# A change to a kernel

A Trainium2 kernel in raw Bass. Each change is traced through the code before it is run; then its result is given, and at the end why.

## The inputs

The reference program's inputs, by name, type and shape:

~~~text
x: float32 [8, 512, 256]
condB_zX: float32 [8]
condB_zY: float32 [8]
condB_zR: float32 [8]
itok_B_0_2: int32 [8]
L0_ffn_router_weight: float32 [256, 8]
L0_ffn_gate_up_proj: float32 [8, 256, 512]
L0_ffn_gate_up_proj_bias: float32 [8, 512]
L0_ffn_down_proj: float32 [8, 256, 256]
L0_ffn_down_proj_bias: float32 [8, 256]
L1_cond_W1: float32 [256, 64]
L1_cond_b1: float32 [64]
L1_cond_v: float32 [64]
L1_ffn_kernel: bfloat16 [256, 256]
L1_ffn_input_scale: float32 [1]
L1_ffn_kernel_scale: float32 [1]
L1_ffn_bias: bfloat16 [256]
~~~

## The kernel

This version passes the check below. Parts that the changes do not touch are left out, as marked.

~~~python
from contextlib import ExitStack
import concourse.bass as bass
from concourse import mybir
ALU = mybir.AluOpType
ACT = mybir.ActivationFunctionType
AX = mybir.AxisListType
F32 = mybir.dt.float32
F32R = mybir.dt.float32r
BF16 = mybir.dt.bfloat16
I32 = mybir.dt.int32
U32 = mybir.dt.uint32
P = 128
ALPHA, LIMIT = 1.702, 7.0
NEG = -1.0e30
EXPONENT_BITS = 0x7F800000
FP8_LEAST_NORMAL = 2.0 ** -6
FP8_GRID = 1.5 * 2.0 ** 20
ROW_BIG = 1.0e6
def later(n, s, k, unroll, count):
    if isinstance(n, int) and n == count - 1:
        return None
    return n + 1, (s + 1) % unroll, k + (1 if s == unroll - 1 else 0)
def steps_peeled(eng, count, unroll, step):
    last = count // unroll - 1
    for n in range(2 * unroll):
        step(n, n % unroll, n // unroll)
    with eng.Fori(2, last) as k:
        for s in range(unroll):
            step(k * unroll + s, s, k)
    for s in range(unroll):
        step(last * unroll + s, s, last)
    return last
def ds(i, n=1):
    return bass.ds(i, n)
def wait_count(eng, semaphore, count):
    if not isinstance(count, int) or count > 0:
        eng.wait_ge(semaphore, count)
def wait_alone(eng, semaphore, count, passed, passed_count):
    eng.wait_ge(passed, passed_count)
    eng.wait_ge(semaphore, count)
def steps(eng, count, unroll, step):
    for n in range(2 * unroll):
        step(n, n % unroll, n // unroll)
    with eng.Fori(2, count // unroll) as k:
        for s in range(unroll):
            step(k * unroll + s, s, k)
def earlier(n, s, k, back, unroll):
    if isinstance(n, int) and n < back:
        return None
    return n - back, (s - back) % unroll, k - (1 if s < back else 0)
def adaln_ffn_kernel(nc, x, zx, zy, zr, kinds, router_w, gate_up_w, gate_up_b, down_w, down_b,
                     w1, b1, v, ffn_k, in_scale, k_scale, ffn_b, out):
    B, S, H = x.shape
    E = router_w.shape[1]
    I = down_w.shape[1]
    A = w1.shape[1]
    F = ffn_k.shape[1]
    GU = 2 * I
    TB = S // P
    NT = B * TB
    KH, KI = H // P, I // P
    assert B == E and H == I == F == 256 and TB == 4 and B % 2 == 0
    UNROLL = 4
    MOST = (2 * B * S - E) // P + E
    NB = -(-MOST // UNROLL) * UNROLL
    T = B * S
    GT = 8
    MW = 2 * S - P
# ... lines 69 to 72 left out
    u_rows = nc.dram_tensor("u_rows", [T, H], F32).ap()
    y_rows = nc.dram_tensor("y_rows", [2 * T, H], F32).ap()
    u_v = u_rows.rearrange("(b t p) h -> b p t h", p=P, t=TB)
    y_v = y_rows.rearrange("(c b t p) h -> c b p t h", p=P, t=TB, b=B)
    score_rows = nc.dram_tensor("score_rows", [B, S], F32).ap()
    max_rows = nc.dram_tensor("max_rows", [B, S], F32).ap()
    with ExitStack() as ctx:
        def sem(name):
            return ctx.enter_context(nc.semaphore(name))
        def memory(scope):
            return lambda name, shape, dt=F32: scope.enter_context(nc.sbuf_tensor(name, shape, dt))
        bank = [ctx.enter_context(nc.psum_tensor(f"bank{i}", [P, 512], F32)) for i in range(8)]
        sb = memory(ctx)
        X = sb("X", [P, NT, H + 1])
        tok_w = sb("tok_w", [P, 2, NT])
        ident = sb("ident", [P, P])
        with ExitStack() as ab:
# ... lines 90 to 96 left out
            ones2 = sb("ones2", [2, P], F32R)
            block_expert = sb("block_expert", [1, NB], I32)
            slot_src = sb("slot_src", [P, NB], U32)
            slot_dst = sb("slot_dst", [P, NB], U32)
# ... lines 101 to 253 left out
        rowT_psum = sem("rowT_psum")
        rowT_hi_ready = sem("rowT_hi_ready")
        rowT_lo_ready = sem("rowT_lo_ready")
        gu_psum = sem("gu_psum")
        gate_ready = sem("gate_ready")
        up_ready = sem("up_ready")
        tanh_ready = sem("tanh_ready")
        glu_ready = sem("glu_ready")
        act_ready = sem("act_ready")
        actT_psum = sem("actT_psum")
        actT_hi_ready = sem("actT_hi_ready")
        actT_lo_ready = sem("actT_lo_ready")
        down_psum = sem("down_psum")
        outs_ready = sem("outs_ready")
        outs_stored = [sem(f"outs_stored{i}") for i in range(UNROLL)]
        c_loaded = sem("c_loaded")
# ... lines 270 to 305 left out
        ZX, ZY, ZR, ZRN, SLOPE = range(5)
# ... lines 307 to 313 left out
        X_DMAS, W_DMAS, BIAS_DMAS, PLACE_DMAS = 5, 2, 2, 6
        N_CONST_A = 12
        N_Z = 9
        C_DMAS = 9
        GROUPS = 2 * NT // GT
        block = ctx.enter_context(nc.Block())
        @block.sync
        def _(sp):
# ... lines 322 to 326 left out
            def load(n, s, k):
                sp.dma_start(X[:, ds(n * TB, TB), 0:H],
                             x_v[ds(n)].rearrange("b p t h -> (b p) t h")).then_inc(x_loaded[s], 16)
                wait_count(sp, lap_ready, 2 * (n - 1))
                for row, tiles, first in ((0, slice(0, 1), 1), (0, slice(1, TB), P - 1),
                                          (1, slice(0, TB - 1), P), (1, slice(TB - 1, TB), S - 2)):
                    count = tiles.stop - tiles.start
                    sp.dma_start(halo[row:row + 1, s, tiles, :],
                                 x[ds(n), first:first + 1 + P * (count - 1):P, :]).then_inc(x_loaded[s], 16)
                wait_count(sp, raw_used, 2 * n)
                sp.dma_start(raw_gu[:], gate_up_v[ds(n)].rearrange("e p k f -> (e p) k f")).then_inc(w_loaded, 16)
                sp.dma_start(raw_dn[:], down_v[ds(n)].rearrange("e p k h -> (e p) k h")).then_inc(w_loaded, 16)
            steps(sp, B, 2, load)
            sp.wait_ge(bias_step, 5)
            for half in range(2):
                for two in range(2):
                    part = E * GU // P // 2
                    sp.dma_start(gu_bias[half:half + 1, two].bitcast(F32).rearrange("r e i -> r (e i)"),
                                 flat_gb[:, half, two * part:(two + 1) * part].bitcast(F32)
                                 ).then_inc(bias_placed, 16)
                sp.dma_start(dn_bias[half:half + 1].bitcast(F32).rearrange("r e i -> r (e i)"),
# ... lines 348 to 360 left out
            def load_y(n, s, k):
                wait_count(sp, mixed, n - 1)
                for c in range(2):
                    sp.dma_start(picks[:, s, c], y_v[c, ds(n)].rearrange("b p t h -> (b p) t h")).then_inc(y_loaded[s], 16)
                if (last := earlier(n, s, k, 1, 2)) is not None:
                    keep(*last)
            def keep(n, s, k):
                sp.wait_ge(xT_psum, 2 * n + 2)
                sp.dma_start(X[:, ds(n * TB, TB), 0:H], mix[:, s]).then_inc(mixed_kept[s], 16)
                sp.wait_ge(row_ready, n + 1)
                sp.dma_start(score_rows[ds(n), :], score_row[0:1, s, :]).then_inc(row_stored[s], 16)
# ... lines 372 to 379 left out
            def spread_max(n, s, k):
                wait_count(sp, expo_ready, TB * (n - 1))
                sp.dma_start(neg_max[:, s, :],
                             max_rows[ds(n), :].rearrange("b s -> (b s)").partition_broadcast(P)).then_inc(max_loaded[s], 16)
            steps(sp, B, 2, spread_max)
        @block.gpsimd
        def _(pool):
# ... lines 387 to 406 left out
            def step_a(n, s, k):
                pool.wait_ge(x_loaded[s], 16 * X_DMAS * (k + 1))
                wait_count(pool, u_ready, n - 1)
                xn = X[:, ds(n * TB, TB), :]
                pool.tensor_tensor(pair[:, s, :, 1:H - 1], xn[:, :, 0:H - 2], xn[:, :, 2:H],
                                   ALU.add).then_inc(pair_ready, 1)
                pool.tensor_tensor(pair[:, s, :, 0:H:H - 1], xn[:, :, 1:H - 1:H - 3], xn[:, :, 1:H - 1:H - 3],
                                   ALU.add).then_inc(pair_ready, 1)
                pool.wait_ge(hi_ready, 2 * n + 2)
                pool.tensor_tensor(dn_lo[:, ds(n)].rearrange("p e k h -> p (e k) h"), raw_dn[:],
                                   dn_hi[:, ds(n)].bitcast(F32).rearrange("p e k h -> p (e k) h"),
                                   ALU.subtract).then_inc(raw_used, 1)
# ... lines 419 to 428 left out
            AHEAD = 2 * UNROLL
            for n in range(NB + AHEAD):
# ... lines 431 to 438 left out
                if m >= 0:
                    pool.wait_ge(outs_ready, m + 1)
                    pool.indirect_dma_start(
                        out=y_rows, out_offset=bass.IndirectOffsetOnAxis(ap=slot_dst[:, m:m + 1], axis=0),
                        in_=outs[:, m % UNROLL, :], in_offset=None, bounds_check=2 * T - 1,
                        oob_is_err=False).then_inc(outs_stored[m % UNROLL], 16)
            for s in range(UNROLL):
                pool.wait_ge(outs_stored[s], 16 * (NB // UNROLL))
# ... lines 447 to 455 left out
                               pattern=[[-1, P]], channel_multiplier=1).then_inc(tables, 1)
            def step_c(n, s, k):
                if (last := earlier(n, s, k, 1, 2)) is not None:
                    add_bias(*last)
                pool.wait_ge(grid_ready, n + 1)
                pool.tensor_tensor(scaled[:], scaled[:], grid[:], ALU.add).then_inc(lifted, 1)
                pool.wait_ge(lifted, n + 1)
                wait_count(pool, quantT_psum, n)
                pool.tensor_tensor(quant[:], scaled[:], grid[:], ALU.subtract).then_inc(quant_ready, 1)
            def add_bias(n, s, k):
                pool.wait_ge(ffn_ready, 2 * n + 2)
                wait_count(pool, result_ready, n)
                pool.tensor_tensor(ffn_sum[:], ffn[:], bias_f[:].unsqueeze(1).broadcast_to([P, TB, F]),
                                   ALU.add).then_inc(ffn_sum_ready, 1)
            steps(pool, B, 2, step_c)
            add_bias(B - 1, 1, 0)
        @block.scalar
        def _(a):
            def step_a(n, s, k):
                a.wait_ge(w_loaded, 16 * W_DMAS * (n + 1))
                a.activation(gu_hi[:, ds(n)].rearrange("p e k (two i) -> p (e k) two i", two=2),
                             raw_gu[:].rearrange("p k (i two) -> p k two i", two=2), ACT.Copy).then_inc(hi_ready, 1)
                a.activation(dn_hi[:, ds(n)].rearrange("p e k h -> p (e k) h"), raw_dn[:],
                             ACT.Copy).then_inc(hi_ready, 1)
                a.wait_ge(u_ready, n + 1)
                a.dma_start(u_v[ds(n)].rearrange("b p t h -> (b p) t h"), flow[:, s]).then_inc(u_kept[s], 16)
                transposed(n)
            def transposed(n):
                wait_count(a, logitsT_psum, n)
                for half in range(KH):
                    a.wait_ge(uT_psum, 2 * n + half + 1)
                    a.activation(uT[:, half], uT_bank[half][:], ACT.Copy).then_inc(uT_ready, 1)
                a.wait_ge(logitsT_psum, n + 1)
                wait_count(a, logits_psum, n)
                a.activation(logitsT[:], logitT_bank, ACT.Copy).then_inc(logitsT_ready, 1)
            steps(a, B, 2, step_a)
            a.wait_ge(gap_ready, 1)
            a.activation(odds[:, 1], odds[:, 0], ACT.Exp).then_inc(odds_ready, 1)
            a.wait_ge(slots_ready, 2)
            def rows_rounded(n, s, k):
                d = s % 2
                a.wait_ge(rowT_psum, n + 1)
                wait_count(a, gu_psum, n - 1)
                a.activation(rowT_hi[:, d], bank[2 + d][:, 0:KH * P].rearrange("p (k n) -> p k n", k=KH),
                             ACT.Copy).then_inc(rowT_hi_ready, 1)
            def step_b(n, s, k):
                if (last := earlier(n, s, k, 2, UNROLL)) is not None:
                    transposed_act(*last)
                if (after := later(n, s, k, UNROLL, NB)) is not None:
                    rows_rounded(*after)
                if (last := earlier(n, s, k, 3, UNROLL)) is not None:
                    finish_down(*last)
                activate(n, s, k)
            def activate(n, s, k):
                a.wait_ge(gate_ready, n + 1)
                wait_count(a, act_ready, n - 1)
                a.activation(tanh[:, s % 2], gate[:, s % 2], ACT.Tanh, scale=ALPHA).then_inc(tanh_ready, 1)
            def transposed_act(n, s, k):
                a.wait_ge(actT_psum, n + 1)
                wait_count(a, down_psum, n - 1)
                a.activation(actT_hi[:, s % 2],
                             bank[4 + s % 2][:, 0:KI * P].rearrange("p (k n) -> p k n", k=KI),
                             ACT.Copy).then_inc(actT_hi_ready, 1)
            def finish_down(n, s, k):
                a.wait_ge(down_psum, n + 1)
                if not (isinstance(n, int) and n < UNROLL):
                    a.wait_ge(outs_stored[s], 16 * k)
                a.activation(outs[:, s, :], bank[6 + s % 2][:, 0:H], ACT.Copy).then_inc(outs_ready, 1)
            rows_rounded(0, 0, 0)
            K = steps_peeled(a, NB, UNROLL, step_b)
            transposed_act(NB - 2, UNROLL - 2, K)
            finish_down(NB - 3, UNROLL - 3, K)
            finish_down(NB - 2, UNROLL - 2, K)
            transposed_act(NB - 1, UNROLL - 1, K)
            finish_down(NB - 1, UNROLL - 1, K)
            a.wait_ge(c_loaded, 16 * C_DMAS)
            def scores_of(n, s, k):
                for half in range(KH):
                    a.wait_ge(xT_psum, 2 * n + half + 1)
                    wait_count(a, hidden_psum, n)
                    a.activation(xT[:, half], bank[half][:], ACT.Copy).then_inc(xT_ready, 1)
                a.wait_ge(hidden_psum, n + 1)
                wait_count(a, score_psum, n)
                a.activation(hidden[:], bank[2][0:A, :], ACT.Tanh, bias=b1_sb[:, 0:1]).then_inc(hidden_ready, 1)
            steps(a, B, 2, scores_of)
            def pool_of(n, s, k):
                for l in range(TB):
                    a.wait_ge(expo_ready, TB * n + l + 1)
                    wait_count(a, pool_psum, TB * (n - 1))
                    a.activation(probs[:, s, l], expo[:, l % 2], ACT.Exp,
                                 bias=score_col[:, l, ds(n)]).then_inc(probs_ready, 1)
                if (last := earlier(n, s, k, 1, 2)) is not None:
                    finish(*last)
                if (last := earlier(n, s, k, 2, 2)) is not None:
                    store(*last)
            def finish(n, s, k):
                a.wait_ge(quantT_psum, n + 1)
                wait_count(a, ffn_psum, 2 * n)
                a.activation(quantT[:], bank[4][:].bitcast(BF16).rearrange("p (k n) -> p k n", k=KH),
                             ACT.Copy).then_inc(quantT_ready, 1)
                wait_count(a, ffn_sum_ready, n)
                for g in range(2):
                    a.wait_ge(ffn_psum, 2 * n + g + 1)
                    a.activation(ffn[:, 2 * g:2 * g + 2, :], bank[5 + g][:].rearrange("p (t f) -> p t f", f=F),
                                 ACT.Copy, scale=scales[:, 2:3]).then_inc(ffn_ready, 1)
            def store(n, s, k):
                a.wait_ge(result_ready, n + 1)
                a.dma_start(out_v[ds(n)].rearrange("b p t h -> (b p) t h"), result[:, s]).then_inc(result_stored[s], 16)
# ... lines 564 to 570 left out
        def _(pe):
            def step_a(n, s, k):
# ... lines 573 to 577 left out
                for g in range(2):
                    pe.matmul(lap[g][:], diff_n[:, s], X[:, ds(n * TB + 2 * g, 2), 0:H], start=True, stop=False)
                    pe.matmul(lap[g][:], edge_n[:, s], halo[:, s, 2 * g:2 * g + 2, :], start=False,
                              stop=True).then_inc(lap_ready, 1)
                if (last := earlier(n, s, k, 2, 2)) is not None:
                    logits_transposed(*last)
                if (last := earlier(n, s, k, 1, 2)) is not None:
                    route(*last)
            def route(n, s, k):
                pe.wait_ge(u_ready, n + 1)
                wait_count(pe, uT_ready, 2 * n)
                for half in range(KH):
                    for t in range(TB):
                        mm = pe.transpose(uT_bank[half][:, t * P:(t + 1) * P],
                                          flow[:, s, t, half * P:(half + 1) * P], ident[:])
                    mm.then_inc(uT_psum, 1)
                pe.wait_ge(uT_ready, 2 * n + 2)
                wait_count(pe, logitsT_ready, n)
                for half in range(KH):
                    mm = pe.matmul(logitT_bank, router_sb[:, half, :], uT[:, half, :],
                                   start=(half == 0), stop=(half == KH - 1))
                mm.then_inc(logitsT_psum, 1)
            def logits_transposed(n, s, k):
                for t in range(TB):
                    mm = pe.transpose(logit_bank[:, t, :], logitsT[:, t * P:(t + 1) * P], ident[0:E, 0:E])
                mm.then_inc(logits_psum, 1)
            pe.wait_ge(pool_const, N_CONST_A)
            pe.wait_ge(router_loaded, 16)
            steps(pe, B, 2, step_a)
            pe.wait_ge(logitsT_ready, B - 1)
            pe.wait_ge(logits_ready, B - 2)
            logits_transposed(B - 2, 0, 0)
            route(B - 1, 1, 0)
            pe.wait_ge(logitsT_ready, B)
            pe.wait_ge(logits_ready, B - 1)
            logits_transposed(B - 1, 1, 0)
            pe.wait_ge(picked_ready, 1)
            pe.matmul(rank_bank, above[:], picked[:], start=True, stop=True)
            pe.matmul(total_bank, ones_b[:], picked[:], start=True, stop=True).then_inc(ranks_ready, 1)
            for g in range(GROUPS):
                pe.wait_ge(is_q_ready, g + 1)
                pe.wait_ge(is_b_ready, 2 * g + 2)
                pe.wait_ge(is_b_tile, g + 1)
                for j in range(GT):
                    mm = pe.matmul(turn_bank, is_q[:, g % 2, j, :], is_b_of[:, g % 2, j],
                                   start=(g == 0 and j == 0), stop=(g == GROUPS - 1 and j == GT - 1))
                mm.then_inc(turned, 1)
            def rows_transposed(n, s, k):
                pe.wait_ge(rows_loaded[s], 16 * (k + 1))
                wait_count(pe, rowT_lo_ready, n - 1)
                for half in range(KH):
                    mm = pe.transpose(bank[2 + s % 2][:, half * P:(half + 1) * P],
                                      rows[:, s, half * P:(half + 1) * P], ident[:])
                mm.then_inc(rowT_psum, 1)
            def split_product(acc, hi, lo, w_hi, w_lo, bias, expert, parts):
                pe.matmul(acc, ones2[:], bias, start=True, stop=False)
                for part in range(parts):
                    for left, right in ((hi, w_hi), (hi, w_lo), (lo, w_hi)):
                        mm = pe.matmul(acc, left[:, part, :],
                                       right[:, ds(expert), part, :].rearrange("p e f -> p (e f)"),
                                       start=False, stop=(part == parts - 1 and left is lo))
                return mm
            def gate_up(n, s, k):
                d = s % 2
                expert = pe.value_load(block_expert[0:1, ds(n)], min_val=0, max_val=E - 1)
                pe.wait_ge(rowT_hi_ready, n + 1)
                pe.wait_ge(rowT_lo_ready, n + 1)
                wait_count(pe, up_ready, n - 1)
                split_product(bank[d][:], rowT_hi[:, d], rowT_lo[:, d], gu_hi, gu_lo,
                              gu_bias[:, :, ds(expert), :].rearrange("r two e i -> r two (e i)"), expert, KH).then_inc(gu_psum, 1)
            def act_transposed(n, s, k):
                d = s % 2
                pe.wait_ge(act_ready, n + 1)
                wait_count(pe, actT_lo_ready, n - 1)
                for half in range(KI):
                    mm = pe.transpose(bank[4 + d][:, half * P:(half + 1) * P],
                                      act[:, d, half * P:(half + 1) * P], ident[:])
                mm.then_inc(actT_psum, 1)
            def down(n, s, k):
                d = s % 2
                expert = pe.value_load(block_expert[0:1, ds(n)], min_val=0, max_val=E - 1)
                pe.wait_ge(actT_hi_ready, n + 1)
                pe.wait_ge(actT_lo_ready, n + 1)
                wait_count(pe, outs_ready, n - 1)
                split_product(bank[6 + d][:, 0:H], actT_hi[:, d], actT_lo[:, d], dn_hi, dn_lo,
                              dn_bias[:, ds(expert), :].rearrange("r e h -> r (e h)"), expert, KI).then_inc(down_psum, 1)
            def step_b(n, s, k):
                if (after := later(n, s, k, UNROLL, NB)) is not None:
                    rows_transposed(*after)
                gate_up(n, s, k)
                for back, then in ((2, down), (1, act_transposed)):
                    if (last := earlier(n, s, k, back, UNROLL)) is not None:
                        then(*last)
            pe.wait_ge(experts_ready, 1)
            pe.wait_ge(slots_ready, 2)
            pe.wait_ge(bias_placed, 16 * PLACE_DMAS)
            rows_transposed(0, 0, 0)
            K = steps_peeled(pe, NB, UNROLL, step_b)
            down(NB - 2, UNROLL - 2, K)
            act_transposed(NB - 1, UNROLL - 1, K)
            down(NB - 1, UNROLL - 1, K)
            def scores_of(n, s, k):
                pe.wait_ge(mixed, n + 1)
                for half in range(KH):
                    wait_count(pe, xT_ready, 2 * n - 1 + half)
                    for t in range(TB):
                        mm = pe.transpose(bank[half][:, t * P:(t + 1) * P],
                                          mix[:, s, t, half * P:(half + 1) * P], ident[:])
                    mm.then_inc(xT_psum, 1)
                pe.wait_ge(xT_ready, 2 * n + 2)
                wait_count(pe, hidden_ready, n)
                for half in range(KH):
                    mm = pe.matmul(bank[2][0:A, :], w1_sb[:, half, :], xT[:, half, :],
                                   start=(half == 0), stop=(half == KH - 1))
                mm.then_inc(hidden_psum, 1)
                pe.wait_ge(hidden_ready, n + 1)
                wait_count(pe, col_ready, n)
                wait_count(pe, row_ready, n)
                for t in range(TB):
                    pe.matmul(bank[4][:, t:t + 1], hidden[:, t * P:(t + 1) * P], v_sb[:],
                              start=True, stop=True)
                pe.matmul(bank[3][0:1, :], v_sb[:], hidden[:], start=True,
                          stop=True).then_inc(score_psum, 1)
            pe.wait_ge(outs_ready, NB)
            pe.wait_ge(c_loaded, 16 * C_DMAS)
            steps(pe, B, 2, scores_of)
            def pool_of(n, s, k):
                pe.wait_ge(probs_ready, TB * (n + 1))
                for j in range(TB):
                    wait_count(pe, pooled_ready, TB * (n - 1) + j + 1)
                    for l in range(TB):
                        mm = pe.matmul(bank[j][:, 0:H + 1], probs[:, s, l, j * P:(j + 1) * P],
                                       X[:, ds(n * TB + l), :].rearrange("p t h -> p (t h)"),
                                       start=(l == 0), stop=(l == TB - 1))
                    mm.then_inc(pool_psum, 1)
                if (last := earlier(n, s, k, 1, 2)) is not None:
                    finish(*last)
            def finish(n, s, k):
                pe.wait_ge(quant_ready, n + 1)
                wait_count(pe, quantT_ready, n)
                qT = bank[4][:].bitcast(BF16)
                for half in range(KH):
                    for t in range(TB):
# ... lines 721 to 741 left out
        def _(dve):
# ... lines 743 to 773 left out
            def matrices(n, s, k):
                wait_count(dve, lap_ready, 2 * (n - 1))
                dve.tensor_scalar(slant[:, s], ident[:], zs[:, SLOPE, ds(n)], None, ALU.mult).then_inc(matrix_step, 1)
                dve.wait_ge(matrix_step, n + 1)
                dve.scalar_tensor_tensor(out=diff_n[:, s], in0=diff[:], scalar=zs[:, ZY, ds(n)],
                                         in1=slant[:, s], op0=ALU.mult, op1=ALU.add).then_inc(matrix_ready, 1)
                dve.tensor_scalar(edge_n[:, s], edge[:], zs[0:2, ZY, ds(n)], None,
                                  ALU.mult).then_inc(matrix_ready, 1)
            def step_a(n, s, k):
                if isinstance(n, int) and n == 0:
                    matrices(0, 0, 0)
                u = flow[:, s]
                xn = X[:, ds(n * TB, TB), 0:H]
                dve.wait_ge(x_loaded[s], 16 * X_DMAS * (k + 1))
                if not (isinstance(n, int) and n < 2):
                    dve.wait_ge(u_kept[s], 16 * k)
                    dve.wait_ge(uT_psum, 2 * n - 2)
                dve.scalar_tensor_tensor(out=u, in0=xn, scalar=zs[:, ZRN, ds(n)], in1=xn, op0=ALU.mult,
                                         op1=ALU.mult).then_inc(flow_step, 1)
                if (after := later(n, s, k, 2, B)) is not None:
                    matrices(*after)
                dve.wait_ge(pair_ready, 2 * n + 2)
# ... lines 796 to 805 left out
                dve.tensor_tensor(gu_lo[:, ds(n)].rearrange("p e k (two i) -> p (e k) two i", two=2),
                                  raw_gu[:].rearrange("p k (i two) -> p k two i", two=2),
                                  gu_hi[:, ds(n)].bitcast(F32).rearrange("p e k (two i) -> p (e k) two i", two=2),
                                  ALU.subtract).then_inc(raw_used, 1)
                if (last := earlier(n, s, k, 2, 2)) is not None:
                    best_two(*last)
            def best_two(n, s, k):
# ... lines 813 to 825 left out
            K = steps_peeled(dve, B, 2, step_a)
            best_two(B - 2, 0, K)
            best_two(B - 1, 1, K)
            done = [0]
            def then(instruction):
                done[0] += 1
                instruction.then_inc(route_step, 1)
                dve.wait_ge(route_step, done[0])
            dve.wait_ge(top_ready, 2 * B)
            dve.tensor_tensor(odds[:, 0], top[:, :, 1], top[:, :, 0], ALU.subtract).then_inc(gap_ready, 1)
            for c in range(2):
                op = dve.tensor_tensor(pick[:, c], expert_f[:].unsqueeze(2).broadcast_to([P, E, NT]),
                                       top_i[:, :, c].unsqueeze(1).broadcast_to([P, E, NT]), ALU.is_equal)
            then(op)
            dve.tensor_tensor(picked[:], pick[:, 0], pick[:, 1], ALU.add).then_inc(picked_ready, 1)
            dve.wait_ge(ranks_ready, 1)
            then(dve.tensor_copy(totals[:], total_bank))
            flat = lambda m: m[:].rearrange("p e t -> p (e t)")
            then(dve.tensor_tensor_scan(flat(upto), flat(follow), flat(totals), 0.0, ALU.mult, ALU.add))
            COUNT, PADDED, END, FILLED, ONE = range(5)
            ends_of = lambda i: ends[:, i, :]
            dve.tensor_copy(ends_of(COUNT), upto[:, :, NT - 1])
            then(dve.memset(ends_of(ONE), 1.0))
            then(dve.tensor_scalar(ends_i[:, 0, :], ends_of(COUNT), float(P - 1), None, ALU.add))
            then(dve.tensor_scalar(ends_i[:, 1, :], ends_i[:, 0, :], 7, 7, ALU.logical_shift_right,
                                   ALU.logical_shift_left))
            then(dve.tensor_copy(ends_of(PADDED), ends_i[:, 1, :]))
            then(dve.tensor_tensor_scan(ends_of(END), ends_of(ONE), ends_of(PADDED), 0.0, ALU.mult, ALU.add))
            then(dve.tensor_tensor(ends_of(PADDED), ends_of(END), ends_of(PADDED), ALU.subtract))
            then(dve.tensor_tensor(ends_of(FILLED), ends_of(PADDED), ends_of(COUNT), ALU.add))
            then(dve.tensor_tensor(upto[:], upto[:], totals[:], ALU.subtract))
            then(dve.tensor_tensor(upto[:], upto[:], rank_bank, ALU.add))
            then(dve.tensor_tensor(upto[:], upto[:], ends_of(PADDED).unsqueeze(2).broadcast_to([P, E, NT]),
                                   ALU.add))
            for c in range(2):
                op = dve.tensor_tensor(pick[:, c], pick[:, c], upto[:], ALU.mult)
            then(op)
            for c in range(2):
                op = dve.tensor_reduce(slot_f[:, c, :], pick[:, c].rearrange("p e t -> p t e"), AX.X, ALU.add)
            then(op)
            then(dve.tensor_copy(slot_i[:, 0], slot_f[:]))
            dve.tensor_scalar(slot_i[:, 1], slot_i[:, 0], P - 1, None, ALU.bitwise_and)
            then(dve.tensor_scalar(slot_i[:, 2], slot_i[:, 0], 7, None, ALU.logical_shift_right))
            dve.tensor_copy(slot_q[:], slot_i[:, 1])
            then(dve.tensor_copy(slot_b[:], slot_i[:, 2]))
            q_all, b_all = (m[:].rearrange("p c t -> p (c t)") for m in (slot_q, slot_b))
            for g in range(GROUPS):
                d, tiles = g % 2, slice(g * GT, (g + 1) * GT)
                wait_count(dve, turned, g - 1)
                dve.tensor_tensor(is_b[:, d], column[:, 0:NB].unsqueeze(1).broadcast_to([P, GT, NB]),
                                  b_all[:, tiles].unsqueeze(2).broadcast_to([P, GT, NB]),
                                  ALU.is_equal).then_inc(is_b_ready, 1)
                dve.tensor_tensor(is_q[:, d], column[:].unsqueeze(1).broadcast_to([P, GT, P]),
                                  q_all[:, tiles].unsqueeze(2).broadcast_to([P, GT, P]),
                                  ALU.is_equal).then_inc(is_q_ready, 1)
                dve.wait_ge(is_b_ready, 2 * g + 1)
                dve.tensor_scalar(is_b_of[:, d, :, 0, :], is_b[:, d], row_one[:, 0:1], None,
                                  ALU.mult).then_inc(is_b_ready, 1)
            then(dve.tensor_tensor(blk_past, blk_f[:].unsqueeze(2).broadcast_to([1, NB, E]),
                                   ends[0:1, END, :].unsqueeze(1).broadcast_to([1, NB, E]), ALU.is_ge))
            then(dve.tensor_reduce(blk_e[:], blk_past, AX.X, ALU.add))
            dve.tensor_scalar(block_expert[:], blk_e[:], float(E - 1), None, ALU.min).then_inc(experts_ready, 1)
            NUMBER, OUTSIDE, SECOND, ROW = range(4)
            dve.wait_ge(turned, GROUPS)
            then(dve.tensor_copy(pair_no[:, ROW], turn_bank[:, 0, :]))
            then(dve.scalar_tensor_tensor(out=pair_no[:, NUMBER], in0=turn_bank[:, 1, :], scalar=float(P),
                                          in1=pair_no[:, ROW], op0=ALU.mult, op1=ALU.add))
            dve.tensor_scalar(pair_no[:, OUTSIDE], pair_no[:, NUMBER], 1.0, ROW_BIG, ALU.is_lt, ALU.mult)
            then(dve.tensor_scalar(pair_no[:, SECOND], pair_no[:, NUMBER], float(T) + 0.5, -float(T),
                                   ALU.is_gt, ALU.mult))
            dve.scalar_tensor_tensor(out=slot_dst[:], in0=pair_no[:, NUMBER], scalar=-1.0,
                                     in1=pair_no[:, OUTSIDE], op0=ALU.add,
                                     op1=ALU.add).then_inc(slots_ready, 1)
            then(dve.scalar_tensor_tensor(out=pair_no[:, ROW], in0=pair_no[:, NUMBER], scalar=-1.0,
                                          in1=pair_no[:, SECOND], op0=ALU.add, op1=ALU.add))
            dve.tensor_scalar(slot_src[:], pair_no[:, ROW], 0.0, None, ALU.max).then_inc(slots_ready, 1)
            dve.wait_ge(odds_ready, 1)
            then(dve.tensor_scalar(odds[:, 2], odds[:, 1], 1.0, None, ALU.add))
            then(dve.reciprocal(tok_w[:, 0, :], odds[:, 2]))
            then(dve.tensor_tensor(tok_w[:, 1, :], odds[:, 1], tok_w[:, 0, :], ALU.mult))
            def rows_low(n, s, k):
                d = s % 2
                dve.wait_ge(rowT_hi_ready, n + 1)
                wait_count(dve, gu_psum, n - 1)
                dve.tensor_tensor(rowT_lo[:, d], bank[2 + d][:, 0:KH * P].rearrange("p (k n) -> p k n", k=KH),
                                  rowT_hi[:, d].bitcast(F32), ALU.subtract).then_inc(rowT_lo_ready, 1)
            def step_b(n, s, k):
                if (last := earlier(n, s, k, 2, UNROLL)) is not None:
                    act_low(*last)
                if (after := later(n, s, k, UNROLL, NB)) is not None:
                    rows_low(*after)
                if (last := earlier(n, s, k, 1, UNROLL)) is not None:
                    activated(*last)
                clip(n, s, k)
            def clip(n, s, k):
                d = s % 2
                dve.wait_ge(gu_psum, n + 1)
                wait_count(dve, act_ready, n - 1)
                dve.tensor_scalar(gate[:, d], bank[d][:, 0:I], LIMIT, 0.5, ALU.min,
                                  ALU.mult).then_inc(gate_ready, 1)
                dve.tensor_scalar(up[:, d], bank[d][:, I:GU], LIMIT + 1.0, 1.0 - LIMIT, ALU.min,
                                  ALU.max).then_inc(up_ready, 1)
                dve.wait_ge(up_ready, n + 1)
                dve.tensor_tensor(glu[:, d], gate[:, d], up[:, d], ALU.mult).then_inc(glu_ready, 1)
            def activated(n, s, k):
                d = s % 2
                dve.wait_ge(tanh_ready, n + 1)
                dve.wait_ge(glu_ready, n + 1)
                wait_count(dve, actT_psum, n - 1)
                dve.scalar_tensor_tensor(out=act[:, d], in0=tanh[:, d], scalar=1.0, in1=glu[:, d],
                                         op0=ALU.add, op1=ALU.mult).then_inc(act_ready, 1)
            def act_low(n, s, k):
                d = s % 2
                dve.wait_ge(actT_hi_ready, n + 1)
                wait_count(dve, down_psum, n - 1)
                dve.tensor_tensor(actT_lo[:, d], bank[4 + d][:, 0:KI * P].rearrange("p (k n) -> p k n", k=KI),
                                  actT_hi[:, d].bitcast(F32), ALU.subtract).then_inc(actT_lo_ready, 1)
            rows_low(0, 0, 0)
            K = steps_peeled(dve, NB, UNROLL, step_b)
            act_low(NB - 2, UNROLL - 2, K)
            activated(NB - 1, UNROLL - 1, K)
            act_low(NB - 1, UNROLL - 1, K)
            tdone = [0]
            def table(instruction):
                tdone[0] += 1
                instruction.then_inc(table_step, 1)
                dve.wait_ge(table_step, tdone[0])
            dve.wait_ge(c_loaded, 16 * C_DMAS)
            dve.wait_ge(tables, 7)
            table(dve.reciprocal(scales[:, 3:5], scales[:, 0:2]))
            table(dve.tensor_scalar(k_scaled[:], k_raw[:], scales[:, 4:5], None, ALU.mult))
            table(dve.tensor_scalar(k_grid[:].bitcast(I32), k_scaled[:].bitcast(I32), EXPONENT_BITS, None,
                                    ALU.bitwise_and))
            table(dve.tensor_scalar(k_grid[:], k_grid[:], FP8_LEAST_NORMAL, FP8_GRID, ALU.max, ALU.mult))
            table(dve.tensor_tensor(k_scaled[:], k_scaled[:], k_grid[:], ALU.add))
            table(dve.tensor_tensor(k_quant[:], k_scaled[:], k_grid[:], ALU.subtract))
            table(dve.tensor_tensor(scales[:, 2:3], scales[:, 0:1], scales[:, 1:2], ALU.mult))
            table(dve.tensor_copy(counts[:, 0, :], counts_i[:]))
            table(dve.tensor_scalar(counts[:, 1, :], counts[:, 0, :], -1.0, float(S + 1), ALU.mult, ALU.add))
            dve.memset(counts[:, 2, :], float(S - 1))
            table(dve.tensor_copy(kind_row[:, 0, :], kind_row_i[:, 0, :]))
            table(dve.reciprocal(counts[:], counts[:]))
            dve.tensor_scalar(kind_row[:, 1, :], kind_row[:, 0, :], 0.0, -2.0, ALU.is_equal, ALU.mult)
            table(dve.tensor_scalar(kind_row[:, 2, :], kind_row[:, 0, :], 1.0, None, ALU.is_equal))
            table(dve.tensor_tensor(kind_row[:, 1, :], kind_row[:, 1, :], kind_row[:, 2, :], ALU.subtract))
            table(dve.tensor_scalar(kind_row_i[:, 1, :], kind_row[:, 1, :], 2.0, None, ALU.add))
            table(dve.tensor_copy(kind_of[:, 0:1], kind_i[:]))
            dve.tensor_scalar(kind_of[:, 1:2], kind_of[:, 0:1], 0.0, NEG, ALU.not_equal, ALU.mult)
            dve.tensor_scalar(kind_of[:, 2:3], kind_of[:, 0:1], 1.0, NEG, ALU.not_equal, ALU.mult)
            dve.tensor_scalar(kind_of[:, 4:5], kind_of[:, 0:1], 1.0, None, ALU.is_equal)
            table(dve.tensor_scalar(kind_of[:, 5:6], kind_of[:, 0:1], 0.0, None, ALU.is_equal))
            table(dve.tensor_tensor(kind_of[:, 4:5], kind_of[:, 4:5], kind_of[:, 5:6], ALU.add))
            table(dve.tensor_scalar(kind_of[:, 3:4], kind_of[:, 4:5], NEG, None, ALU.mult))
            def mix_of(n, s, k):
                dve.wait_ge(y_loaded[s], 16 * 2 * (k + 1))
                if not (isinstance(n, int) and n < 2):
                    dve.wait_ge(mixed_kept[s], 16 * k)
                for c in range(2):
# ... lines 984 to 991 left out
                op.then_inc(mixed, 1)
                if (last := earlier(n, s, k, 1, 2)) is not None:
                    copy_scores(*last)
            def copy_scores(n, s, k):
                dve.wait_ge(score_psum, n + 1)
                if not (isinstance(n, int) and n < 2):
                    dve.wait_ge(row_stored[s], 16 * k)
                dve.tensor_copy(score_row[:, s, :], bank[3][0:1, :]).then_inc(row_ready, 1)
                dve.tensor_copy(score_col[:, :, ds(n)].rearrange("p t n -> p (t n)"),
                                bank[4][:, 0:TB]).then_inc(col_ready, 1)
# ... lines 1002 to 1004 left out
            def stat(instruction):
                mdone[0] += 1
                instruction.then_inc(max_step, 1)
                dve.wait_ge(max_step, mdone[0])
            dve.wait_ge(scores_loaded, 16)
            LOWEST = -3.0e38
# ... lines 1011 to 1022 left out
            def exponents(n, s, k):
                kind = dve.value_load(kind_row_i[0:1, 1, ds(n)], min_val=0, max_val=2)
                dve.wait_ge(max_loaded[s], 16 * (k + 1))
                for l in range(TB):
                    lo = S - P - P * l
                    wait_count(dve, probs_ready, TB * n + l - 1)
                    dve.tensor_tensor(expo[:, l % 2], neg_max[:, s, :],
                                      masks[:, ds(kind), lo:lo + S].rearrange("p m s -> p (m s)"),
                                      ALU.add).then_inc(expo_ready, 1)
            def pool_of(n, s, k):
                if (after := later(n, s, k, 2, B)) is not None:
                    exponents(*after)
                kind = dve.value_load(kind_row_i[0:1, 1, ds(n)], min_val=0, max_val=2)
                for j in range(TB):
                    dve.wait_ge(pool_psum, TB * n + j + 1)
# ... lines 1038 to 1049 left out
                dve.tensor_scalar(grid[:], grid[:], FP8_LEAST_NORMAL, FP8_GRID, ALU.max,
                                  ALU.mult).then_inc(grid_ready, 1)
                if (last := earlier(n, s, k, 1, 2)) is not None:
                    add_up(*last)
            def add_up(n, s, k):
                dve.wait_ge(ffn_sum_ready, n + 1)
                if not (isinstance(n, int) and n < 2):
                    dve.wait_ge(result_stored[s], 16 * k)
                dve.tensor_tensor(result[:, s], X[:, ds(n * TB, TB), 0:H], ffn_sum[:],
                                  ALU.add).then_inc(result_ready, 1)
# ... lines 1060 to 1062 left out
_INS = ["x", "condB_zX", "condB_zY", "condB_zR", "itok_B_0_2", "L0_ffn_router_weight", "L0_ffn_gate_up_proj",
        "L0_ffn_gate_up_proj_bias", "L0_ffn_down_proj", "L0_ffn_down_proj_bias", "L1_cond_W1", "L1_cond_b1",
        "L1_cond_v", "L1_ffn_kernel", "L1_ffn_input_scale", "L1_ffn_kernel_scale", "L1_ffn_bias"]
def kernel(**inputs):
    import numpy as np
    import concourse.bacc as bacc
    from concourse.bass_utils import run_bass_kernel_spmd
    nc = bacc.Bacc("TRN2", target_bir_lowering=False, num_devices=1)
    arrays, args = {}, []
    for name in _INS:
        a = np.ascontiguousarray(inputs[name])
        arrays[f"in_{name}"] = a
        args.append(nc.dram_tensor(f"in_{name}", a.shape, mybir.dt.from_np(a.dtype), kind="ExternalInput").ap())
    args.append(nc.dram_tensor("out_0", inputs["x"].shape, F32, kind="ExternalOutput").ap())
    adaln_ffn_kernel(nc, *args)
    r = run_bass_kernel_spmd(nc, [arrays], core_ids=[0])
    return r.results[0]["out_0"]
~~~

## The check

Each version is built for the chip and then run in the instruction-level simulator with its race detector on. The run must end, and the outputs must be finite and agree with the reference within bounds. A version can fail by a data race, a semaphore race, a deadlock, NaN or inf, wrong values, a read of memory that it has not written, or a refusal by the build. The simulator fills memory that was never written with NaN and refuses most reads of bytes that still belong to an earlier tile.

## Change 1, to the kernel above

~~~diff
--- before.py
+++ after.py
@@ -495,7 +495,6 @@
             def rows_rounded(n, s, k):
                 d = s % 2
                 a.wait_ge(rowT_psum, n + 1)
-                wait_count(a, gu_psum, n - 1)
                 a.activation(rowT_hi[:, d], bank[2 + d][:, 0:KH * P].rearrange("p (k n) -> p k n", k=KH),
                              ACT.Copy).then_inc(rowT_hi_ready, 1)
             def step_b(n, s, k):
@@ -508,11 +507,9 @@
                 activate(n, s, k)
             def activate(n, s, k):
                 a.wait_ge(gate_ready, n + 1)
-                wait_count(a, act_ready, n - 1)
                 a.activation(tanh[:, s % 2], gate[:, s % 2], ACT.Tanh, scale=ALPHA).then_inc(tanh_ready, 1)
             def transposed_act(n, s, k):
                 a.wait_ge(actT_psum, n + 1)
-                wait_count(a, down_psum, n - 1)
                 a.activation(actT_hi[:, s % 2],
                              bank[4 + s % 2][:, 0:KI * P].rearrange("p (k n) -> p k n", k=KI),
                              ACT.Copy).then_inc(actT_hi_ready, 1)
@@ -624,7 +621,6 @@
                 mm.then_inc(turned, 1)
             def rows_transposed(n, s, k):
                 pe.wait_ge(rows_loaded[s], 16 * (k + 1))
-                wait_count(pe, rowT_lo_ready, n - 1)
                 for half in range(KH):
                     mm = pe.transpose(bank[2 + s % 2][:, half * P:(half + 1) * P],
                                       rows[:, s, half * P:(half + 1) * P], ident[:])
@@ -632,50 +628,47 @@
             def split_product(acc, hi, lo, w_hi, w_lo, bias, expert, parts):
                 pe.matmul(acc, ones2[:], bias, start=True, stop=False)
                 for part in range(parts):
-                    for left, right in ((hi, w_hi), (hi, w_lo), (lo, w_hi)):
+                    for left, right in ((hi, w_hi), (lo, w_hi), (hi, w_lo)):
                         mm = pe.matmul(acc, left[:, part, :],
                                        right[:, ds(expert), part, :].rearrange("p e f -> p (e f)"),
-                                       start=False, stop=(part == parts - 1 and left is lo))
+                                       start=False, stop=(part == parts - 1 and right is w_lo))
                 return mm
-            def gate_up(n, s, k):
+            def gate_up(n, s, k, expert):
                 d = s % 2
-                expert = pe.value_load(block_expert[0:1, ds(n)], min_val=0, max_val=E - 1)
-                pe.wait_ge(rowT_hi_ready, n + 1)
                 pe.wait_ge(rowT_lo_ready, n + 1)
-                wait_count(pe, up_ready, n - 1)
                 split_product(bank[d][:], rowT_hi[:, d], rowT_lo[:, d], gu_hi, gu_lo,
                               gu_bias[:, :, ds(expert), :].rearrange("r two e i -> r two (e i)"), expert, KH).then_inc(gu_psum, 1)
             def act_transposed(n, s, k):
                 d = s % 2
                 pe.wait_ge(act_ready, n + 1)
-                wait_count(pe, actT_lo_ready, n - 1)
                 for half in range(KI):
                     mm = pe.transpose(bank[4 + d][:, half * P:(half + 1) * P],
                                       act[:, d, half * P:(half + 1) * P], ident[:])
                 mm.then_inc(actT_psum, 1)
-            def down(n, s, k):
+            def down(n, s, k, expert):
                 d = s % 2
-                expert = pe.value_load(block_expert[0:1, ds(n)], min_val=0, max_val=E - 1)
-                pe.wait_ge(actT_hi_ready, n + 1)
                 pe.wait_ge(actT_lo_ready, n + 1)
-                wait_count(pe, outs_ready, n - 1)
                 split_product(bank[6 + d][:, 0:H], actT_hi[:, d], actT_lo[:, d], dn_hi, dn_lo,
                               dn_bias[:, ds(expert), :].rearrange("r e h -> r (e h)"), expert, KI).then_inc(down_psum, 1)
+            def expert_of(n):
+                return pe.value_load(block_expert[0:1, ds(n)], min_val=0, max_val=E - 1)
             def step_b(n, s, k):
+                expert = expert_of(n)
+                if (last := earlier(n, s, k, 2, UNROLL)) is not None:
+                    down(*last, expert_of(last[0]))
+                if (last := earlier(n, s, k, 1, UNROLL)) is not None:
+                    act_transposed(*last)
                 if (after := later(n, s, k, UNROLL, NB)) is not None:
                     rows_transposed(*after)
-                gate_up(n, s, k)
-                for back, then in ((2, down), (1, act_transposed)):
-                    if (last := earlier(n, s, k, back, UNROLL)) is not None:
-                        then(*last)
+                gate_up(n, s, k, expert)
             pe.wait_ge(experts_ready, 1)
             pe.wait_ge(slots_ready, 2)
             pe.wait_ge(bias_placed, 16 * PLACE_DMAS)
             rows_transposed(0, 0, 0)
             K = steps_peeled(pe, NB, UNROLL, step_b)
-            down(NB - 2, UNROLL - 2, K)
+            down(NB - 2, UNROLL - 2, K, expert_of(NB - 2))
             act_transposed(NB - 1, UNROLL - 1, K)
-            down(NB - 1, UNROLL - 1, K)
+            down(NB - 1, UNROLL - 1, K, expert_of(NB - 1))
             def scores_of(n, s, k):
                 pe.wait_ge(mixed, n + 1)
                 for half in range(KH):
@@ -906,7 +899,6 @@
             def rows_low(n, s, k):
                 d = s % 2
                 dve.wait_ge(rowT_hi_ready, n + 1)
-                wait_count(dve, gu_psum, n - 1)
                 dve.tensor_tensor(rowT_lo[:, d], bank[2 + d][:, 0:KH * P].rearrange("p (k n) -> p k n", k=KH),
                                   rowT_hi[:, d].bitcast(F32), ALU.subtract).then_inc(rowT_lo_ready, 1)
             def step_b(n, s, k):
@@ -920,7 +912,6 @@
             def clip(n, s, k):
                 d = s % 2
                 dve.wait_ge(gu_psum, n + 1)
-                wait_count(dve, act_ready, n - 1)
                 dve.tensor_scalar(gate[:, d], bank[d][:, 0:I], LIMIT, 0.5, ALU.min,
                                   ALU.mult).then_inc(gate_ready, 1)
                 dve.tensor_scalar(up[:, d], bank[d][:, I:GU], LIMIT + 1.0, 1.0 - LIMIT, ALU.min,
@@ -931,13 +922,11 @@
                 d = s % 2
                 dve.wait_ge(tanh_ready, n + 1)
                 dve.wait_ge(glu_ready, n + 1)
-                wait_count(dve, actT_psum, n - 1)
                 dve.scalar_tensor_tensor(out=act[:, d], in0=tanh[:, d], scalar=1.0, in1=glu[:, d],
                                          op0=ALU.add, op1=ALU.mult).then_inc(act_ready, 1)
             def act_low(n, s, k):
                 d = s % 2
                 dve.wait_ge(actT_hi_ready, n + 1)
-                wait_count(dve, down_psum, n - 1)
                 dve.tensor_tensor(actT_lo[:, d], bank[4 + d][:, 0:KI * P].rearrange("p (k n) -> p k n", k=KI),
                                   actT_hi[:, d].bitcast(F32), ALU.subtract).then_inc(actT_lo_ready, 1)
             rows_low(0, 0, 0)
~~~

### Trace

1. The diff, in order.
 - ACT `rows_rounded` loses `gu_psum >= n-1` (guards `rowT_hi`).
 - ACT `activate` loses `act_ready >= n-1` (guards `tanh`), and `transposed_act` loses `down_psum >= n-1` (guards `actT_hi`).
 - PE `rows_transposed` loses `rowT_lo_ready >= n-1` (banks 2/3).
 - `split_product` reorders the three products, and `stop` now follows `w_lo`.
 - PE `gate_up` loses the `rowT_hi_ready` and `up_ready` waits (banks 0/1). `act_transposed` loses `actT_lo_ready` (banks 4/5). `down` loses `actT_hi_ready` and `outs_ready` (banks 6/7).
 - `value_load` moves into `expert_of`.
 - PE `step_b` becomes `down(n-2)`, `act_transposed(n-1)`, `rows_transposed(n+1)`, `gate_up(n)`. Tail calls pass an expert.
 - DVE `rows_low`, `clip`, `activated` and `act_low` each lose a backward wait.

2. `rows_rounded(n+1)` overwrites `rowT_hi[:, (n+1)%2]`, last read by `gate_up(n-1)`. Can it write early? It waits `rowT_psum >= n+2`, incremented by `rows_transposed(n+1)` in PE step n, after `gate_up(n-1)` in step n-1. The Trainium skill's TensorE page states that matmuls start and complete in program order, so the increment implies that `gate_up(n-1)` is complete. With n = 5: `rowT_psum` 7 follows `gate_up(4)`. `rows_low` inherits this through `rowT_hi_ready`.

3. `rows_transposed(n+1)` overwrites bank `2 + (n+1)%2`, read by `rows_rounded(n-1)` and `rows_low(n-1)`. PE passed `rowT_lo_ready >= n` in `gate_up(n-1)`, and `rows_low(n-1)` itself waited on `rowT_hi_ready >= n`. Both readers are finished. The same chain covers the dropped forward wait on `rowT_hi_ready` in `gate_up`.

4. `gate_up(n)` overwrites bank `n%2`, read by `clip(n-2)`. PE has just waited `act_ready >= n` in `act_transposed(n-1)`. That comes from `activated(n-1)`, issued on DVE after `clip(n-2)`, whose last operation was preceded by `dve.wait_ge(up_ready, ...)` on both bank readers (`up_ready >= n-1`; `gate_ready` comes before it in the FIFO). The bank is free.

5. `down(m)` overwrites bank `6 + m%2`, read by `finish_down(m-2)`. It waits `actT_lo_ready >= m+1`, which needs `transposed_act(m)` in ACT step m+2, while `finish_down(m-2)` ran in ACT step m+1 on that strict FIFO. For m = 4: step 5 holds `finish_down(2)`, step 6 holds `transposed_act(4)`. This is ordered. `act_transposed(n-1)` overwrites bank `4 + (n-1)%2`, read by `act_low(n-3)`, and `down(n-3)` in PE step n-1 waited for exactly that.

6. The other removed guards:
 - `activate(n)` writes `tanh[:, n%2]`, read by `activated(n-2)`; its `gate_ready >= n+1` comes from `clip(n)`, later in the DVE FIFO.
 - `clip(n)` writes `gate[:, n%2]`, read by `activate(n-2)`; `activated(n-2)` waited `tanh_ready >= n-1` earlier.
 - `activated(n-1)` writes `act[:, (n-1)%2]`, read by `act_transposed(n-3)`; `act_low(n-3)` waited on `actT_hi_ready`, which needs that transpose's increment.
 - `transposed_act(m)` and `act_low(m)` overwrite `actT_hi`/`actT_lo` slots read by `down(m-2)`; `actT_psum >= m+1` follows `down(m-1)` in the new PE order.

 No lost edge shows up here, provided the loop advances.

7. `split_product`: per part the order is (hi, w_hi), (lo, w_hi), (hi, w_lo). The bias matmul starts the group, all nine-or-fewer others use `start=False`, and the last has `right is w_lo` at `part == parts-1`. The sum has the same terms and a single stop. `expert_of(0)` runs in step 0, after `pe.wait_ge(experts_ready, 1)`, so `block_expert` is written.

8. Does the new PE order still agree with the orders on ACT and DVE, which the diff leaves alone? The unchanged orders are:
 - ACT step n: `transposed_act(n-2)`, `rows_rounded(n+1)`, `finish_down(n-3)`, `activate(n)`.
 - DVE step n: `act_low(n-2)`, `rows_low(n+1)`, `activated(n-1)`, `clip(n)`.

 Prologue: `rows_transposed(0)` gives `rowT_psum` 1, then `rowT_hi_ready` 1 and `rowT_lo_ready` 1.
 Step 0: PE has no earlier blocks and runs `rows_transposed(1)` (`rowT_psum` 2), then `gate_up(0)` (`gu_psum` 1). ACT runs `rows_rounded(1)` (`rowT_hi_ready` 2) and `activate(0)` (`tanh_ready` 1). DVE runs `rows_low(1)` (`rowT_lo_ready` 2) and `clip(0)` (`gate_ready`, `up_ready`, `glu_ready` 1).

9. Step 1, by hand.
 - PE: `earlier(1, ..., 2)` is None, so no `down`. `act_transposed(0)` reaches `pe.wait_ge(act_ready, n + 1)` with n = 0, so it needs `act_ready >= 1`. The value is 0.
 - DVE: no `act_low`. `rows_low(2)` comes before `activated(0)` and waits `rowT_hi_ready >= 3`. The value is 2.
 - ACT: `rows_rounded(2)` waits `rowT_psum >= 3`. The value is 2.
 - PE: the third `rowT_psum` increment is in `rows_transposed(2)`, which now stands behind `act_transposed(0)` in step 1.

 The only increment of `act_ready` is in `activated`, and `activated(0)` is behind `rows_low(2)` on DVE. The cycle is PE on `act_ready`, DVE on `rowT_hi_ready`, ACT on `rowT_psum`, PE.

10. Could something open it? `later(1, ...)` returns block 2, since NB is well above 2, so neither rows call is skipped. The waits sit in each engine's own in-order stream, so `rows_transposed(2)` cannot pass PE's wait. In the old order, `rows_transposed(2)` came first in step 1 and `act_transposed(0)` last, which supplied `rowT_psum` 3 before PE asked for `act_ready` 1. Pool and the DMAs feed `rows_loaded` and take `outs_ready`; they increment none of the three semaphores.

11. Is another failure met first? Up to the stall PE, ACT and DVE work only on blocks 0 and 1, in banks 2, 3 and 0, with no slot that the removed backward waits guard yet reused, so those guards are not exercised. Lines left out (best_two, finish, mix_of, pool_of, step_a among them) are not in the changed loop. The build sees legal operands. The forecast is therefore a certain stall at expert-loop step 1 on every schedule: PE, ACT and DVE should wait on each other for ever.

Verdict before the run: it deadlocks (chance of passing: 2 in 100).

### Result

The version deadlocked.

~~~text
DeadlockException: Deadlock detected!
simulate(): machine quiescent with 26 timeline(s) still parked — deadlock:
  core 0 I-1334: parked on SemWait { wait: SyncWait { sync_type: semaphore, id: 146, ant_name: Some("rowT_psum"), wait_mode: sem_ge_imm, wait_value: Some(3), wait_reg: None }, receive_overhead_ns: 8 }
  core 0 I-201: parked on SemWait { wait: SyncWait { sync_type: semaphore, id: 160, ant_name: Some("outs_stored0"), wait_mode: sem_ge_imm, wait_value: Some(288), wait_reg: None }, receive_overhead_ns: 0 }
[cut]
~~~

## Trying a fix

Step 9 already found this fault. The message's `rowT_psum` wait of 3 needs the third transpose increment, from `rows_transposed(2)`, held behind `act_transposed(0)` in PE `step_b`. The separate `outs_stored0` wait of 288 is for stores that never come. The message is cut.

~~~diff
--- before.py
+++ after.py
@@ -655,10 +655,10 @@
             def step_b(n, s, k):
                 expert = expert_of(n)
+                if (after := later(n, s, k, UNROLL, NB)) is not None:
+                    rows_transposed(*after)
                 if (last := earlier(n, s, k, 2, UNROLL)) is not None:
                     down(*last, expert_of(last[0]))
                 if (last := earlier(n, s, k, 1, UNROLL)) is not None:
                     act_transposed(*last)
-                if (after := later(n, s, k, UNROLL, NB)) is not None:
-                    rows_transposed(*after)
                 gate_up(n, s, k, expert)
             pe.wait_ge(experts_ready, 1)
~~~

With `rows_transposed(n+1)` first, `rowT_psum` reaches n+2 before PE asks for `act_ready >= n`, so ACT and DVE can advance. It still follows `gate_up(n-1)`, which waited on `rowT_lo_ready`, so the row banks and `rowT_hi` slots are free. `act_transposed(n-1)` still precedes `gate_up(n)`, and `down(n-3)` still precedes `act_transposed(n-1)`, so the other dropped guards stay covered. The remaining risk is a slot-reuse race that the early stall hid; a pass is likely. Chance of passing: 90 in 100.

The patched version passed the check.

The run confirms that moving `rows_transposed` to the front of PE `step_b` opens the cycle, and the simulator found no race in the reused slots; the patched version was not run on a chip. The patch cures the fault with no added wait. It gives up one part of the change, the place of `rows_transposed` behind `down` and `act_transposed`. The reordered products and the removed guards were not tested one by one.

## Why change 1 failed

The deciding rule comes from the code: each engine's stream passes its waits in order, so an increment behind a wait cannot feed that wait. Before the change, PE issued `rows_transposed(2)` and `gate_up(1)` ahead of `act_transposed(0)`; the first of the two kept the cycle open. The same semaphore cycle would hang a chip (not run); the Trainium skill's page on debugging hangs names unsatisfiable waits as a cause.

The trace in hindsight. Step 9 decided it from printed lines, and step 10 rightly closes the escape routes, though what it says of Pool and `rows_loaded` rests in part on lines left out (431 to 438). The failing run stopped before any slot that the removed guards of steps 2 to 6 protect was reused, so it says nothing on those guards. The patched version keeps all those removals, and its pass agrees with those steps in the simulator; it does not settle the chip.

To carry over. When one engine's stages are reordered in a software pipeline, write out the first full step of every engine with semaphore values, and check that no wait now stands ahead of the increment which, through the unchanged orders on the other engines, has to feed it.
